# A change to a kernel

A Trainium2 kernel in raw Bass. Each change is traced through the code before it is run; then its result is given, and at the end why.

## The inputs

From the reference program:

~~~python
kernel_name = 'mk_seq_preln_d1_jaxref_r8_1b211a'
~~~

The reference program's inputs, by name, type and shape:

~~~text
L0_attn_out: float32 [8, 512, 128]
L0_attn_W_write: float32 [128, 128]
L0_attn_W_read: float32 [128, 128]
L0_attn_W_alpha: float32 [1, 128]
L0_attn_W_beta: float32 [1, 128]
L0_attn_A_log: float32 [1]
L0_attn_dt_bias: float32 [1]
L0_ffn_Wr: float32 [128, 8]
L0_ffn_br: float32 [8]
L0_ffn_W1: float32 [8, 128, 512]
L0_ffn_b1: float32 [8, 512]
L0_ffn_W2: float32 [8, 512, 128]
L0_ffn_b2: float32 [8, 128]
~~~

## The kernel

This version passes the check below. Parts that the changes do not touch are left out, as marked.

~~~python
from contextlib import ExitStack
import concourse.bass as bass
from concourse import mybir
P = 128
TILES = 4
LEVELS = 7
LN_EPS = 1e-5
TOP_P = 0.8
X_SCALE = 16.0
FAR = 1e30
RSQRT_SEED = float(0x5F3759DF)
ALU = mybir.AluOpType
# ... lines 13 to 19 left out
def preln_layer(nc, x_in, W_write, W_read, W_alpha, W_beta, A_log, dt_bias, Wr, br, W1, b1, W2, b2, out):
    B, T, D = x_in.shape
    E, _, F = W1.shape
    N = T // P
    H = B // TILES
    G = N * B
    FB = F // P
# ... lines 27 to 31 left out
    with ctx:
# ... lines 33 to 36 left out
        x_all = sb("x_all", [P, N, B, D])
# ... lines 38 to 41 left out
        w2p = sb("w2p", [P, 2, E, FB, D], F16)
# ... lines 43 to 60 left out
        after = sb("after", [P, P])
# ... lines 62 to 66 left out
        stats = sb("stats", [P, G, 6])
        mv = sb("mv", [P, G, 2])
        sc = {k: sb("sc_" + k, [P, G]) for k in
# ... lines 70 to 95 left out
        hp = [w1f[:, E // 2 * i:E // 2 * (i + 1), :].rearrange("p e f -> p (e f)").bitcast(F16).rearrange(
# ... lines 97 to 109 left out
        gates = [sb(f"gates{h}", [P, TILES, E]) for h in range(H)]
        gT = [sb(f"gT{h}", [E, TILES, P]) for h in range(H)]
        bank = [ctx.enter_context(nc.psum_tensor(f"bank{i}", [P, 512], F32)) for i in range(8)]
        tl = lambda b: bank[b][:, :].rearrange("p (t c) -> p t c", t=TILES)
# ... lines 114 to 116 left out
        ATT_FIRST = ((0, 1, 2), (4, 5, 6))
        PREP, UP, DOWN = 3, (4, 5), (6, 7)
# ... lines 119 to 122 left out
        PART = ((0, B), (B, G))
        x_landed = [sem(f"x_landed{n}") for n in range(N)]
# ... lines 125 to 131 left out
        stats_done = sem("stats_done")
        rk_made, rkT_ps, rkT_sb, z_ps = (sem(s) for s in ("rk_made", "rkT_ps", "rkT_sb", "z_ps"))
        exp_in, exp_out = sem("exp_in"), sem("exp_out")
        ld_ready, cum_ps, cols_ready = sem("ld_ready"), sem("cum_ps"), sem("cols_ready")
        base_ready = sem("base_ready")
        scale_ready, wmax_part, small_scaled = sem("scale_ready"), sem("wmax_part"), sem("small_scaled")
# ... lines 138 to 141 left out
        w1_hi, w1_lo, w2_hi, w2_lo = sem("w1_hi"), sem("w1_lo"), sem("w2_hi"), sem("w2_lo")
        m = {k: sem("moe_" + k) for k in
             ("link", "xn", "xnT_ps", "xhi", "xlo", "lg_ps", "lg", "e", "gate", "gT_ps", "gT", "b2_ps", "acc0",
              "up_ps", "hf", "hhi", "hlo", "dn_ps", "acc", "stored")}
        block = ctx.enter_context(nc.Block())
        def done(n, h, per=1, k=0):
            return n * (H * per) + (h * per + k + 1)
        def nth(n, per=1, k=0):
            return n * per + (k + 1)
        col = lambda t, n, h, i: t[:, bass.ds(n * B + (TILES * h + i), 1)]
        cols = lambda t, n, h: t[:, bass.ds(n * B + TILES * h, TILES)]
        bc = lambda a, w: a.unsqueeze(2).to_broadcast([P, TILES, w])
# ... lines 154 to 159 stand in the diff
        def _(sp):
            sp.dma_start(x_all[:, 0, :, :], x_v[0]).then_inc(x_landed[0], 16)
            for dst, src in ((wab[:, 0:1], W_alpha.rearrange("h d -> d h")), (wab[:, 1:2], W_beta.rearrange("h d -> d h")),
                             (alog[:, :], row(A_log).to_broadcast([P, 1])), (dtb[:, :], row(dt_bias).to_broadcast([P, 1])),
                             (wrf[:, :], Wr), (br_bc[:, :], row(br).to_broadcast([P, E]))):
                sp.dma_start(dst, src).then_inc(small_landed, 16)
            for n in range(1, N):
                sp.dma_start(x_all[:, n, :, :], x_v[n]).then_inc(x_landed[n], 16)
# ... lines 168 to 170 left out
            with sp.Fori(0, N) as n:
                for h in range(H):
                    sp.wait_ge(m["acc"], 2 + done(n, h, E, E - 1))
                    sp.dma_start(out_v[:, bass.ds(n, 1), TILES * h:TILES * h + TILES, :].rearrange("p a b d -> p (a b) d"),
                                 xg(n, h)).then_inc(m["stored"], 16)
            sp.wait_ge(m["stored"], 16 * N * H)
        @block.gpsimd
        def _(pool):
# ... lines 179 to 184 left out
            pool.affine_select(out=ident[:, :], in_=ident[:, :], compare_op=ALU.not_equal, fill=1.0, base=0,
# ... lines 186 to 224 left out
            def log_decays(n, h):
                for q in range(3):
                    ins = pool.tensor_tensor(ldU[h][:, q, :, :], upto[:, :].unsqueeze(1).to_broadcast([P, TILES, P]),
                                             bc(ldp[:, q, bass.ds(n * B + TILES * h, TILES)], P), ALU.mult)
                ins.then_inc(att[h]["ldU"], 1)
            def keys(n, h):
                a = att[h]
                pool.wait_ge(a["x1"], nth(n))
                pool.tensor_copy(wkx[h][:, :, :],
                                 rkT_all[:, TILES * h:TILES * h + TILES, bass.ds(n * P, P + 1)]).then_inc(a["wkx"], 1)
                log_decays(n, h)
            def first_level(n, h):
                a = att[h]
                pool.wait_ge(a["expB"], nth(n))
                pool.tensor_tensor(rkd[h][:, :, :], wkx[h][:, :, 1:P + 1], expB[h][:, :, :],
                                   ALU.mult).then_inc(a["rkd"], 1)
                pool.wait_ge(a["LT"], nth(n))
                pool.tensor_tensor(Tn[h][:, :, :], LT[h][:, :, :],
                                   join[:, 0, :].unsqueeze(1).to_broadcast([P, TILES, P]), ALU.mult).then_inc(a["tmp0"], 1)
                pool.wait_ge(a["tmp0"], nth(n))
                pool.tensor_tensor(XT[h][:, :, :], Tn[h][:, :, :],
                                   ident[:, :].unsqueeze(1).to_broadcast([P, TILES, P]), ALU.add).then_inc(a["XT0"], 1)
            pool.wait_ge(ld_ready, 3)
            log_decays(0, 1)
            for h in range(H):
# ... lines 250 to 264 stand in the diff
                     (b1r[:, :], b1.rearrange("e (c p) -> (e c) p", p=P))]
            assert len(small) == NSMALL - 6
            for dst, src in small:
# ... lines 268 to 274 left out
            act.activation(b1s[:, :, :].rearrange("p e c -> p (e c)"), bank[7][:, 0:E * FB], ACT.Copy).then_inc(b1T_sb, 1)
            def keep_rkT(n, h):
                act.wait_ge(rkT_ps, done(n, h))
                src = tl(TURN[h] if n == 0 else TURN[0])
                if n == 0:
# ... lines 280 to 291 stand in the diff
                act.activation(s2["u"][:, :, lo:hi], s2["n"][:, :, lo:hi], ACT.Exp).then_inc(act_link, 1)
                act.activation(sc["num"][:, lo:hi], sc["mb"][:, lo:hi], ACT.Exp).then_inc(exp_out, 1)
                act.wait_ge(act_link, 2 + p)
                act.activation(sc["la"][:, lo:hi], s2["u"][:, 0, lo:hi], ACT.Ln, bias=1.0).then_inc(exp_out, 1)
            def decays_exp(p):
                lo, hi = PART[p]
                act.wait_ge(cum_ps, 3 * p + 3)
                for k, name in enumerate(("dexp", "ced", "tail")):
                    act.activation(sc[name][:, lo:hi], sums(p, k, lo, hi), ACT.Exp).then_inc(exp_out, 1)
            for h in range(H):
                keep_rkT(0, h)
            gates_exp(0)
            decays_exp(0)
            act.wait_ge(cols_ready, 1)
            def scaled(dst, bk, name, n, h):
                for i in range(TILES):
                    ins = act.activation(dst[h][:, i, :], tl(bk)[:, i, :], ACT.Copy, scale=col(sc[name], n, h, i))
# ... lines 309 to 312 left out
            def att_expB(n, h, bk):
                act.wait_ge(att[h]["B_ps"], nth(n))
                act.activation(expB[h][:, :, :], tl(bk[0]), ACT.Exp).then_inc(att[h]["expB"], 1)
            def att_dec(n, h, bk):
                act.wait_ge(att[h]["D_ps"], nth(n))
                act.activation(dec[h][:, :, :], tl(bk[0]), ACT.Exp).then_inc(att[h]["dec"], 1)
# ... lines 319 to 321 left out
            def att_x0(n, h, bk):
                act.wait_ge(att[h]["X0_ps"], nth(n))
                act.activation(X[h][:, :, :], tl(bk[2]), ACT.Copy).then_inc(att[h]["X0"], 1)
            def att_xt(n, h, bk, k):
                act.wait_ge(att[h]["turn_ps"], nth(n, LEVELS - 2, k - 1))
                act.activation(XT[h][:, :, :], tl(bk[2]), ACT.Copy).then_inc(att[h]["XT"], 1)
            def att_vnew(n, h, bk):
                act.wait_ge(att[h]["VN_ps"], nth(n))
                scaled(vnew, bk[0], "beta", n, h).then_inc(att[h]["vnew"], 1)
# ... lines 331 to 340 stand in the diff
                    att_keys(n, h, bk)
                if u == 1:
                    att_expB(n, h, bk)
                if u == 3:
                    att_dec(n, h, bk)
                if u == 4:
                    att_v(n, h, bk)
                if u == 7:
# ... lines 349 to 354 stand in the diff
                    att_oT(n, h, bk)
            def prep_at(u, n, h):
                if u == 5:
                    act.wait_ge(m["xnT_ps"], done(n, h))
                    act.activation(xp[h][:, 0, :, :], tl(PREP), ACT.Copy, scale=X_SCALE).then_inc(m["xhi"], 1)
                if u == 10:
                    act.wait_ge(m["lg"], done(n, h))
                    act.activation(pe_[:, :, :], lg[:, :, :], ACT.Exp).then_inc(m["e"], 1)
                if u == 22:
# ... lines 364 to 370 stand in the diff
                    act.wait_ge(m["up_ps"], done(n, h, UNITS, u))
                    act.wait_ge(m["hlo"], done(n, h, UNITS, u))
                    act.activation(hf[u % 2], bank[UP[u % 2]][:, :], ACT.Relu, bias=b1s[:, e, c:c + 1]).then_inc(m["hf"], 1)
                    if c == 0:
                        act.wait_ge(m["dn_ps"], done(n, h, E, e))
                    act.activation(hp[e % 2][:, 0, c, :], bank[UP[u % 2]][:, :], ACT.Relu,
# ... lines 377 to 432 stand in the diff
            def link(ins):
                count[0] += 1
                ins.then_inc(dve_link, 1)
                dve.wait_ge(dve_link, count[0])
            def rsqrt(x, y, q, link):
                link(dve.tensor_scalar(y.bitcast(I32), x.bitcast(I32), -0.5, RSQRT_SEED, ALU.mult, ALU.add))
                for _ in range(3):
# ... lines 440 to 450 stand in the diff
                link(last)
            def norms(p):
                lo, hi = PART[p]
                mean, var = mv[:, lo:hi, 0], mv[:, lo:hi, 1]
                dve.tensor_scalar(s2["v"][:, 0, lo:hi], var, LN_EPS, None, ALU.add)
# ... lines 456 to 458 left out
                link(dve.scalar_tensor_tensor(sc["f"][:, lo:hi], rstd, 1e12, rn, ALU.mult, ALU.min))
                dve.tensor_scalar(sc["one"][:, lo:hi], rstd, 1.0, None, ALU.add)
                dve.scalar_tensor_tensor(sc["nmr"][:, lo:hi], mean, -1.0, rstd, ALU.mult, ALU.mult)
            def read_keys(n, h):
                if n > 0 or h > 0:
                    dve.wait_ge(rkT_ps, done(n - 1, h) if n else h)
                for i in range(TILES):
                    g = n * B + TILES * h + i
                    ins = dve.tensor_scalar(rk[h][:, i, :], x_all[:, n, TILES * h + i, :], mv[:, g, 0:1],
                                            sc["f"][:, g:g + 1], ALU.subtract, ALU.mult)
                ins.then_inc(rk_made, 1)
            def lengths(p):
                lo, hi = PART[p]
                s = sc["nrm"][:, lo:hi]
                link(dve.tensor_tensor(s, s2["v"][:, 1, lo:hi], s2["r"][:, 1, lo:hi], ALU.mult))
                link(dve.tensor_tensor(s, s, s2["r"][:, 0, lo:hi], ALU.mult))
                link(dve.tensor_scalar(s, s, 1e-12, None, ALU.max))
            def gates_in(p):
                lo, hi = PART[p]
                z, na = s2["z"][:, :, lo:hi], s2["n"][:, :, lo:hi]
                dve.wait_ge(z_ps, PART[p][1] // TILES)
                link(dve.tensor_tensor(z, zc(p, lo, hi), sc["nrm"][:, lo:hi].unsqueeze(1).to_broadcast([P, 2, hi - lo]), ALU.mult))
                dve.wait_ge(small_landed, 16 * NSMALL)
                link(dve.tensor_scalar(s2["z"][:, 0, lo:hi], s2["z"][:, 0, lo:hi], dtb[:, :], None, ALU.add))
                dve.scalar_tensor_tensor(na, z, -1.0, z, ALU.mult, ALU.min).then_inc(exp_in, 1)
                dve.tensor_scalar(sc["mb"][:, lo:hi], s2["z"][:, 1, lo:hi], 0.0, None, ALU.min).then_inc(exp_in, 1)
            def gates_out(p):
# ... lines 486 to 492 left out
                dve.tensor_scalar(s["ld"], s["la"], nega[:, :], None, ALU.mult).then_inc(ld_ready, 1)
                dve.tensor_scalar(ldp[:, 0, lo:hi], s["la"], nega[:, :], None, ALU.mult).then_inc(ld_ready, 1)
                dve.wait_ge(ld_ready, 3 * p + 2)
# ... lines 496 to 498 left out
                dve.nop().then_inc(ld_ready, 1)
# ... lines 500 to 502 left out
            def decays_out(p):
                lo, hi = PART[p]
                dve.wait_ge(exp_out, 5 * p + 5)
                dve.tensor_scalar(sc["ndexp"][:, lo:hi], sc["dexp"][:, lo:hi], -1.0, None, ALU.mult).then_inc(cols_ready, 1)
            W1_PIECES = E // 2
            def weight_max(i):
                e = 2 * (i % W1_PIECES)
                if i == 0:
                    dve.wait_ge(w1_landed, 16)
                if i == W1_PIECES:
                    dve.wait_ge(w2_landed, 16 * E)
                t = w1f[:, e:e + 2, :].rearrange("p e f -> p (e f)") if i < W1_PIECES else w2words[:, e * F:(e + 2) * F]
                dve.tensor_reduce(wmaxes[:, i:i + 1], t, AX_X, ALU.max, apply_absolute_value=True).then_inc(wmax_part, 1)
# ... lines 516 to 522 left out
            def weight_scales():
                dve.wait_ge(scale_ready, 2)
                link(dve.scalar_tensor_tensor(wmax[:, 4:5], wmax[:, 4:5], float(P), wmax[:, 7:8], ALU.mult, ALU.add))
                link(dve.tensor_scalar(wmax[:, 4:7], wmax[:, 4:7], 1e-30, None, ALU.max))
                link(dve.tensor_scalar(wmax[:, 4:7].bitcast(I32), wmax[:, 4:7].bitcast(I32), 0x7F800000, None, ALU.bitwise_and))
                link(dve.reciprocal(wmax[:, 4:7], wmax[:, 4:7]))
                link(dve.tensor_scalar(wmax[:, 4:5], wmax[:, 4:5], 2.0 ** 14 / X_SCALE, None, ALU.mult))
                link(dve.tensor_scalar(wmax[:, 5:7], wmax[:, 5:7], 2.0 ** 12, None, ALU.mult))
                dve.nop().then_inc(scale_ready, 1)
            def weight_small():
                b1c = b1s[:, :, :].rearrange("p e c -> p (e c)")
                dve.tensor_scalar(wmax[:, 0:1], wmax[:, 6:7], X_SCALE, None, ALU.mult)
                link(dve.scalar_tensor_tensor(wmax[:, 1:2], wmax[:, 4:5], X_SCALE, wmax[:, 5:6], ALU.mult, ALU.mult))
                link(dve.reciprocal(wmax[:, 0:2], wmax[:, 0:2]))
                dve.tensor_scalar(b1c, b1c, wmax[:, 4:5], X_SCALE, ALU.mult, ALU.mult).then_inc(small_scaled, 1)
                link(dve.tensor_scalar(wrp[:, 0, :], wrf[:, :], wmax[:, 6:7], None, ALU.mult))
                dve.scalar_tensor_tensor(wrp[:, 1, :], wrf[:, :], wmax[:, 6:7], wrp[:, 0, :], ALU.mult,
                                         ALU.subtract).then_inc(small_scaled, 1)
            def att_products(n, h, bk):
# ... lines 542 to 552 left out
            def att_r(n, h, bk):
                a = att[h]
                dve.wait_ge(a["WS_ps"], nth(n))
                dve.wait_ge(a["V"], nth(n))
                for i in range(TILES):
                    ins = dve.scalar_tensor_tensor(R[h][:, i, :], tl(bk[1])[:, i, :], col(sc["ndexp"], n, h, i),
                                                   V[h][:, i, :], ALU.mult, ALU.add)
                ins.then_inc(a["R"], 1)
            def att_tn(n, h, bk, k):
                a = att[h]
                dve.wait_ge(a["T_ps"], nth(n, LEVELS - 1, k - 1))
                dve.tensor_tensor(Tn[h][:, :, :], tl(bk[0]), join[:, k, :].unsqueeze(1).to_broadcast([P, TILES, P]),
                                  ALU.mult).then_inc(a["Tn"], 1)
            def att_x(n, h, bk, k):
                a = att[h]
                if k < LEVELS - 1:
                    dve.wait_ge(a["XC_ps"], nth(n, LEVELS - 2, k - 1))
                    dve.tensor_tensor(X[h][:, :, :], tl(bk[1]), X[h][:, :, :], ALU.add).then_inc(a["X"], 1)
                else:
                    dve.wait_ge(a["last_ps"], nth(n))
                    dve.tensor_tensor(XT[h][:, :, :], tl(bk[1]), XT[h][:, :, :], ALU.add).then_inc(a["A"], 1)
            def att_s(n, h, bk):
                a = att[h]
                dve.wait_ge(a["SN_ps"], nth(n))
                dve.wait_ge(a["OT_ps"], nth(n))
                for i in range(TILES):
                    ins = dve.scalar_tensor_tensor(S[h][:, i, :], S[h][:, i, :], col(sc["ced"], n, h, i),
                                                   tl(bk[1])[:, i, :], ALU.mult, ALU.add)
# ... lines 581 to 586 stand in the diff
                dve.scalar_tensor_tensor(w1p[:, 1, e, :], w1f[:, e, :], wmax[:, 4:5], w1p[:, 0, e, :], ALU.mult,
                                         ALU.subtract).then_inc(w1_lo, 1)
            def att_at(u, n, h):
                bk = ATT
                if u == 4:
                    att_products(n, h, bk)
                if u == 6:
                    att_r(n, h, bk)
                if u in T_AT:
                    att_tn(n, h, bk, T_AT.index(u) + 1)
                if u - 1 in T_AT:
                    att_x(n, h, bk, T_AT.index(u - 1) + 1)
                if u == 22:
                    att_s(n, h, bk)
                if u == 23:
                    att_x1(n, h, bk)
# ... lines 603 to 608 left out
            def prep_at(u, n, h):
# ... lines 610 to 648 left out
                if u == 6:
                    dve.wait_ge(m["xhi"], done(n, h))
                    dve.scalar_tensor_tensor(xp[h][:, 1, :, :], tl(PREP), X_SCALE, xp[h][:, 0, :, :], ALU.mult,
                                             ALU.subtract).then_inc(m["xlo"], 1)
                if u == 8:
                    dve.wait_ge(m["lg_ps"], done(n, h))
# ... lines 655 to 662 left out
                if u == 11:
                    dve.wait_ge(m["e"], done(n, h))
# ... lines 665 to 683 left out
                if u == 17:
                    prior()
                    mlink(dve.tensor_reduce(cumt[:, :, :], cmp1[:, :, :, :], AX_X, ALU.add))
# ... lines 687 to 696 left out
                if u == 21:
                    dve.wait_ge(m["gate"], done(n, h))
                    mlink(dve.tensor_scalar(gates[h][:, :, :], gate[h][:, :, :], wmax[:, 1:2], None, ALU.mult))
                if u == 26:
                    prior()
                    dve.wait_ge(m["b2_ps"], done(n, h))
                    dve.tensor_tensor(xg(n, h), tl(PREP), xg(n, h), ALU.add).then_inc(m["acc0"], 1)
# ... lines 704 to 722 stand in the diff
                        att_at(u, *attn)
                    dve.wait_ge(m["hf"], done(n, h, UNITS, u))
# ... lines 725 to 745 stand in the diff
                ins = dve.tensor_tensor(ldU[0][:, q, :, :], upto[:, :].unsqueeze(1).to_broadcast([P, TILES, P]),
# ... lines 747 to 785 stand in the diff
                between(k, 0)
# ... lines 787 to 819 stand in the diff
                pe.wait_ge(rk_made, done(n, h))
                if n > 0:
                    pe.wait_ge(rkT_sb, n * H + h)
                for i in range(TILES):
                    ins = pe.transpose(tl(TURN[h] if n == 0 else TURN[0])[:, i, :], rk[h][:, i, :], ident[:, :])
                ins.then_inc(rkT_ps, 1)
            def alpha_beta(n, h):
                pe.wait_ge(rkT_sb, done(n, h))
                for i in range(TILES):
                    g = n * B + TILES * h + i
                    ins = pe.matmul(bank[ZC[min(n, 1)]][:, 2 * g:2 * g + 2],
                                    rkT_all[:, TILES * h + i, n * P + 1:n * P + P + 1], wab[:, :], start=True, stop=True)
                ins.then_inc(z_ps, 1)
            def decay_sums(p):
                lo, hi = PART[p]
                pe.wait_ge(ld_ready, 3 * p + 1)
                for k, t in enumerate((upto, ones, after)):
                    pe.matmul(sums(p, k, lo, hi), t[:, :], sc["ld"][:, lo:hi], start=True, stop=True).then_inc(cum_ps, 1)
# ... lines 838 to 841 left out
            pe.transpose(bank[7][:, 0:E * FB], b1r[:, :], ident[0:E * FB, 0:E * FB]).then_inc(b1T_ps, 1)
            for h in range(H):
                turn_rk(0, h)
            for h in range(H):
                alpha_beta(0, h)
# ... lines 847 to 921 left out
            def att_vn(n, h, bk):
                a = att[h]
                pe.wait_ge(a["A"], nth(n))
                for i in range(TILES):
                    ins = pe.matmul(tl(bk[0])[:, i, :], XT[h][:, i, :], R[h][:, i, :], start=True, stop=True)
                ins.then_inc(a["VN_ps"], 1)
            def att_so(n, h, bk):
# ... lines 929 to 938 left out
            def att_o(n, h, bk):
# ... lines 940 to 944 left out
            def att_at(u, n, h):
                bk = ATT
                for at, stage in ((0, att_keys), (1, att_b), (2, att_gq), (3, att_d), (4, att_v), (5, att_ws), (7, att_x0),
                                  (20, att_vn), (21, att_so), (23, att_o)):
                    if u == at:
                        stage(n, h, bk)
                if u in T_AT:
                    att_t(n, h, bk, T_AT.index(u) + 1)
                if u in TURN_AT:
                    att_turn(n, h, bk, TURN_AT.index(u) + 1)
                if u - 1 in T_AT:
                    att_xc(n, h, bk, T_AT.index(u - 1) + 1)
            def prep_at(u, n, h):
                if u == 5:
                    pe.wait_ge(m["xn"], done(n, h))
                    for i in range(TILES):
                        ins = pe.transpose(tl(PREP)[:, i, :], xn[h][:, i, :], ident[:, :])
                    ins.then_inc(m["xnT_ps"], 1)
                if u == 7:
                    pe.wait_ge(m["xlo"], done(n, h))
# ... lines 965 to 970 left out
                if u == 22:
                    pe.wait_ge(m["gate"], done(n, h))
                    for i in range(TILES):
                        ins = pe.transpose(bank[PREP][0:E, i * P:(i + 1) * P], gate[h][:, i, :], ident[:, :])
                    ins.then_inc(m["gT_ps"], 1)
                if u == 24:
                    pe.wait_ge(m["gT"], done(n, h))
# ... lines 978 to 984 stand in the diff
                    pe.wait_ge(m["hhi"], done(n, h, UNITS, u))
                    for j, (a, w) in enumerate(((0, 0), (1, 0), (0, 1))):
# ... lines 987 to 1014 stand in the diff
            decay_sums(0)
            pe.wait_ge(consts, 1)
            pe.wait_ge(cols_ready, 1)
            for stage in (att_b, att_d, att_v, att_ws, att_x0):
# ... lines 1019 to 1042 stand in the diff
                    if k > 1:
                        att_turn(0, h, ATT_FIRST[h], k - 1)
                between(k, 0)
                for h in range(H):
# ... lines 1047 to 1074 stand in the diff
    import numpy as _np
    import concourse.bacc as _bacc
    from concourse import mybir as _mybir
    from concourse.bass_utils import run_bass_kernel_spmd as _run
# ... lines 1079 to 1089 left out
~~~

## The check

Each version is built for the chip and then run in the instruction-level simulator with its race detector on. The run must end, and the outputs must be finite and agree with the reference within bounds. A version can fail by a data race, a semaphore race, a deadlock, NaN or inf, wrong values, a read of memory that it has not written, or a refusal by the build. The simulator fills memory that was never written with NaN and refuses most reads of bytes that still belong to an earlier tile.

## Change 1, to the kernel above

~~~diff
--- before.py
+++ after.py
@@ -154,6 +154,9 @@
         xg = lambda n, h: x_all[:, bass.ds(n, 1), TILES * h:TILES * h + TILES, :].rearrange("p a b d -> p (a b) d")
         NSMALL = 10
         UNITS = E * FB
+        DOWN_LAG, GATHER_LAG = FB + 1, 2 * FB + 1
+        FIRST_ROUTER = ((7, 8), (9, 10, 11), (12, 13, 14), (15, 16, 17, 18), (19, 20, 21, 22), (23, 24, 25, 26))
+        LATER = {6: (0,), 7: (1,), 8: (2, 3), **{s + 5: (s,) for s in range(4, 27)}}
         T_AT = [6 + 2 * k for k in range(1, LEVELS)]
         TURN_AT = [t + 2 for t in T_AT[:-1]]
         @block.sync
@@ -250,15 +253,21 @@
                 first_level(0, h)
             pool.wait_ge(scale_ready, 1)
             pool.partition_all_reduce(wmax[:, 4:8], wmax[:, 0:4], P, RMAX).then_inc(scale_ready, 1)
+            KEYS_AFTER = 1
             for e in range(E):
                 pool.wait_ge(w2_hi, 2 * e + 2)
                 pool.tensor_tensor(w2p[:, 1, e, :, :], w2f[:, e, :, :], w2p[:, 0, e, :, :], ALU.subtract).then_inc(w2_lo, 1)
-            pool.wait_ge(rkT_sb, N * H)
-            pool.wait_ge(ld_ready, 6)
-            with pool.Fori(0, N - 1) as n:
-                for h in range(H):
-                    keys(n + 1, h)
-                    first_level(n + 1, h)
+                if e == KEYS_AFTER:
+                    pool.wait_ge(rkT_sb, N * H)
+                    pool.wait_ge(ld_ready, 6)
+                    keys(1, 0)
+            first_level(1, 0)
+            with pool.Fori(0, N - 2) as n:
+                for group in ((n + 1, 1), (n + 2, 0)):
+                    keys(*group)
+                    first_level(*group)
+            keys(N - 1, 1)
+            first_level(N - 1, 1)
         @block.scalar
         def _(act):
             small = [(wwf[:, :], W_write), (wof[:, :], W_read), (b2_sb[:, :], b2),
@@ -280,12 +289,9 @@
                     act.activation(wkx[h][:, :, 1:P + 1], src, ACT.Copy).then_inc(att[h]["wkx"], 1)
                 act.activation(rkT_all[:, TILES * h:TILES * h + TILES, n * P + 1:n * P + P + 1], src,
                                ACT.Copy).then_inc(rkT_sb, 1)
-            def base(n):
-                act.wait_ge(rk_made, done(n, H - 1))
-                for b in range(B):
-                    g = n * B + b
-                    act.activation(x_all[:, n, b, :], x_all[:, n, b, :], ACT.Identity, scale=sc["one"][:, g:g + 1],
-                                   bias=sc["nmr"][:, g:g + 1]).then_inc(base_ready, 1)
+            def base(n, h, i):
+                act.activation(xg(n, h)[:, i, :], xg(n, h)[:, i, :], ACT.Identity, scale=col(sc["one"], n, h, i),
+                               bias=col(sc["nmr"], n, h, i)).then_inc(base_ready, 1)
             def gates_exp(p):
                 lo, hi = PART[p]
                 act.wait_ge(exp_in, 2 * p + 2)
@@ -331,10 +337,12 @@
             def att_oT(n, h, bk):
                 act.wait_ge(att[h]["OT_ps"], nth(n))
                 act.activation(oT[h][:, :, :], tl(bk[2]), ACT.Copy).then_inc(att[h]["oT"], 1)
-            def split_high(e):
+            def high_1(e):
                 act.activation(w1p[:, 0, e, :], w1f[:, e, :], ACT.Copy, scale=wmax[:, 4:5]).then_inc(w1_hi, 1)
+            def high_2(e):
                 act.activation(w2p[:, 0, e, :, :], w2f[:, e, :, :], ACT.Copy, scale=wmax[:, 5:6]).then_inc(w2_hi, 1)
                 act.activation(w2f[:, e, :, :], w2f[:, e, :, :], ACT.Copy, scale=wmax[:, 5:6]).then_inc(w2_hi, 1)
+            BASE_AT = (9, 11, 13, 15)
             def att_at(u, n, h):
                 bk = ATT
                 if u == 0:
@@ -349,6 +357,8 @@
                     att_x0(n, h, bk)
                 if u in TURN_AT:
                     att_xt(n, h, bk, TURN_AT.index(u) + 1)
+                if u in BASE_AT:
+                    base(n, h, BASE_AT.index(u))
                 if u == 20:
                     att_vnew(n, h, bk)
                 if u == 21:
@@ -364,7 +374,7 @@
                     act.wait_ge(m["gT_ps"], done(n, h))
                     act.activation(gT[h][:, :, :], bank[PREP][0:E, :].rearrange("p (t c) -> p t c", t=TILES),
                                    ACT.Copy).then_inc(m["gT"], 1)
-            def slot(moe, prep, attn):
+            def slot(moe, prep, attn, before):
                 n, h = moe
                 for u in range(UNITS):
                     e, c = divmod(u, FB)
@@ -377,56 +387,64 @@
                                    bias=b1s[:, e, c:c + 1]).then_inc(m["hhi"], 1)
                     if attn:
                         att_at(u, *attn)
+                    if before is None:
+                        for stage in FIRST_ROUTER[u] if u < len(FIRST_ROUTER) else ():
+                            prep_at(stage, *moe)
                     if prep:
-                        prep_at(u, *prep)
+                        for stage in (u,) if before else LATER.get(u, ()):
+                            prep_at(stage, *prep)
             for stage in (att_keys, att_expB, att_dec, att_v, att_x0):
                 for h in range(H):
                     stage(0, h, ATT_FIRST[h])
-            base(0)
+            act.wait_ge(rk_made, H)
+            for h in range(H):
+                for i in range(TILES):
+                    base(0, h, i)
+            keep_rkT(1, 0)
             for k in range(1, LEVELS - 1):
                 for h in range(H):
                     att_xt(0, h, ATT_FIRST[h], k)
+                if k == 1:
+                    keep_rkT(1, 1)
+                    keep_rkT(2, 0)
                 if k == 2:
-                    keep_rkT(1, 0)
+                    keep_rkT(2, 1)
+                    keep_rkT(3, 0)
                 if k == 3:
-                    keep_rkT(1, 1)
+                    keep_rkT(3, 1)
                     act.wait_ge(scale_ready, 3)
                 if k == 4:
-                    keep_rkT(2, 0)
-                    split_high(0)
-                    keep_rkT(2, 1)
-                    split_high(1)
+                    high_1(0)
+                    gates_exp(1)
+                    high_1(1)
+                    high_1(2)
                 if k == 5:
-                    keep_rkT(3, 0)
-                    split_high(2)
-                    keep_rkT(3, 1)
-                    split_high(3)
+                    for e in range(3, 6):
+                        high_1(e)
+                    decays_exp(1)
             for h in range(H):
                 att_vnew(0, h, ATT_FIRST[h])
-            split_high(4)
-            for h in range(H):
+                if h == 0:
+                    high_1(6)
+                    high_1(7)
                 att_oT(0, h, ATT_FIRST[h])
-            split_high(5)
-            for u in range(UNITS):
-                if u == 5:
-                    split_high(6)
-                    split_high(7)
+            for e in range(4):
+                high_2(e)
+            for u in range(6):
                 prep_at(u, 0, 0)
-                if u == 5:
-                    gates_exp(1)
-                if u == 10:
-                    decays_exp(1)
-            for n in range(1, N):
-                base(n)
-            act.wait_ge(cols_ready, 2)
+            for e in range(4, E):
+                high_2(e)
             act.nop().then_inc(m["hhi"], 2)
             act.wait_ge(w1_lo, E)
-            act.wait_ge(w2_lo, E)
-            with act.Fori(0, N - 1) as n:
-                slot((n, 0), (n, 1), (n + 1, 0))
-                slot((n, 1), (n + 1, 0), (n + 1, 1))
-            slot((N - 1, 0), (N - 1, 1), None)
-            slot((N - 1, 1), None, None)
+            act.wait_ge(w2_lo, 2)
+            act.wait_ge(cols_ready, 2)
+            slot((0, 0), (0, 1), (1, 0), None)
+            with act.Fori(0, N - 2) as n:
+                slot((n, 1), (n + 1, 0), (n + 1, 1), (n, 0))
+                slot((n + 1, 0), (n + 1, 1), (n + 2, 0), (n, 1))
+            slot((N - 2, 1), (N - 1, 0), (N - 1, 1), (N - 2, 0))
+            slot((N - 1, 0), (N - 1, 1), None, (N - 2, 1))
+            slot((N - 1, 1), None, None, (N - 1, 0))
         @block.vector
         def _(dve):
             count = [0]
@@ -440,11 +458,11 @@
                     link(dve.scalar_tensor_tensor(q, y, -0.5, y, ALU.mult, ALU.mult))
                     link(dve.tensor_tensor(q, q, x, ALU.mult))
                     link(dve.scalar_tensor_tensor(y, q, 1.5, y, ALU.add, ALU.mult))
-            def statistics(p):
-                for n in range(PART[p][0] // B, PART[p][1] // B):
-                    dve.wait_ge(x_landed[n], 16)
-                    for b in range(B):
-                        dve.bn_stats(stats[:, n * B + b, :], x_all[:, n, b, :]).then_inc(stats_done, 1)
+            def statistics(n):
+                dve.wait_ge(x_landed[n], 16)
+                for b in range(B):
+                    dve.bn_stats(stats[:, n * B + b, :], x_all[:, n, b, :]).then_inc(stats_done, 1)
+            def moments(p):
                 dve.wait_ge(stats_done, PART[p][1])
                 for g in range(*PART[p]):
                     last = dve.bn_aggr(mv[:, g, :], stats[:, g, :])
@@ -581,6 +599,7 @@
                 ins.then_inc(a["S"], 1)
             def att_x1(n, h, bk):
                 dve.wait_ge(att[h]["O_ps"], nth(n))
+                dve.wait_ge(base_ready, done(n, h, TILES, TILES - 1))
                 dve.tensor_tensor(xg(n, h), tl(bk[0]), xg(n, h), ALU.add).then_inc(att[h]["x1"], 1)
             def split_low(e):
                 dve.wait_ge(w1_hi, e + 1)
@@ -704,19 +723,20 @@
                     assert cnt[0] <= LINKS
                     if cnt[0] < LINKS:
                         dve.nop().then_inc(m["link"], LINKS - cnt[0])
-            def slot(moe, prep, attn):
+            def gather(group, e, i):
+                n, h = group
+                if i == 0:
+                    dve.wait_ge(m["dn_ps"], 2 + done(n, h, E, e))
+                    if e == 0:
+                        dve.wait_ge(m["acc0"], done(n, h))
+                    else:
+                        dve.wait_ge(m["acc"], 2 + done(n, h, E, e - 1))
+                ins = dve.scalar_tensor_tensor(xg(n, h)[:, i, :], tl(DOWN[e % 2])[:, i, :], gates[h][:, i, e:e + 1],
+                                               xg(n, h)[:, i, :], ALU.mult, ALU.add)
+                if i == TILES - 1:
+                    ins.then_inc(m["acc"], 1)
+            def slot(moe, prep, attn, before):
                 n, h = moe
-                def gather(e, i):
-                    if i == 0:
-                        dve.wait_ge(m["dn_ps"], 2 + done(n, h, E, e))
-                        if e == 0:
-                            dve.wait_ge(m["acc0"], done(n, h))
-                        else:
-                            dve.wait_ge(m["acc"], 2 + done(n, h, E, e - 1))
-                    ins = dve.scalar_tensor_tensor(xg(n, h)[:, i, :], tl(DOWN[e % 2])[:, i, :], gates[h][:, i, e:e + 1],
-                                                   xg(n, h)[:, i, :], ALU.mult, ALU.add)
-                    if i == TILES - 1:
-                        ins.then_inc(m["acc"], 1)
                 for u in range(UNITS):
                     e, c = divmod(u, FB)
                     if attn:
@@ -725,21 +745,27 @@
                     dve.wait_ge(m["hhi"], 2 + done(n, h, UNITS, u))
                     dve.tensor_tensor(hp[e % 2][:, 1, c, :], hf[u % 2], hp[e % 2][:, 0, c, :],
                                       ALU.subtract).then_inc(m["hlo"], 1)
-                    if e >= 2:
-                        gather(e - 2, c)
+                    if u >= GATHER_LAG:
+                        gather(moe, *divmod(u - GATHER_LAG, TILES))
+                    elif before:
+                        gather(before, *divmod(UNITS + u - GATHER_LAG, TILES))
+                    if before is None:
+                        for stage in FIRST_ROUTER[u] if u < len(FIRST_ROUTER) else ():
+                            prep_at(stage, *moe)
                     if prep:
-                        prep_at(u, *prep)
-                for e in (E - 2, E - 1):
-                    for i in range(TILES):
-                        gather(e, i)
+                        for stage in (u,) if before else LATER.get(u, ()):
+                            prep_at(stage, *prep)
             for h in range(H):
                 dve.nop().then_inc(att[h]["x1"], 1)
             statistics(0)
+            moments(0)
             norms(0)
             for h in range(H):
                 read_keys(0, h)
             lengths(0)
+            statistics(1)
             gates_in(0)
+            statistics(2)
             gates_out(0)
             dve.wait_ge(tri_ready, 1)
             for q in range(3):
@@ -747,39 +773,43 @@
                                         bc(ldp[:, q, 0:TILES], P), ALU.mult)
             ins.then_inc(att[0]["ldU"], 1)
             decays_out(0)
-            statistics(1)
+            statistics(3)
+            moments(1)
             norms(1)
+            weight_max(0)
             dve.wait_ge(zero_done, 1 + H + H)
             for h in range(H):
                 dve.nop().then_inc(att[h]["S"], 1)
             def between(k, part):
-                if k <= 2:
-                    weight_max(4 * k - 4 + 2 * part)
-                    weight_max(4 * k - 3 + 2 * part)
-                if k == 3:
+                if k <= 3:
+                    read_keys(k, part)
+                    weight_max(2 * k + part)
+                if k == 4:
                     if part == 0:
                         weight_bounds()
-                    read_keys(1, part)
-                if k == 4 and part == 0:
-                    weight_scales()
-                if k == 4 and part == 1:
-                    weight_small()
-                    read_keys(2, 0)
+                        lengths(1)
+                    else:
+                        weight_scales()
                 if k == 5:
                     if part == 0:
-                        read_keys(2, 1)
+                        gates_in(1)
+                        weight_small()
                         split_low(0)
                     else:
-                        read_keys(3, 0)
                         split_low(1)
-                if k == 6 and part == 0:
-                    read_keys(3, 1)
-                    split_low(2)
-                if k == 6 and part == 1:
-                    split_low(3)
-            for stage in (att_products, att_r):
-                for h in range(H):
-                    stage(0, h, ATT_FIRST[h])
+                        split_low(2)
+                if k == 6:
+                    if part == 0:
+                        gates_out(1)
+                        split_low(3)
+                    else:
+                        split_low(4)
+                        split_low(5)
+            for h in range(H):
+                att_products(0, h, ATT_FIRST[h])
+            for h in range(H):
+                att_r(0, h, ATT_FIRST[h])
+            weight_max(1)
             for k in range(1, LEVELS):
                 for h in range(H):
                     att_tn(0, h, ATT_FIRST[h], k)
@@ -787,33 +817,28 @@
                 for h in range(H):
                     att_x(0, h, ATT_FIRST[h], k)
                 between(k, 1)
-            for h in range(H):
-                att_s(0, h, ATT_FIRST[h])
-            lengths(1)
-            split_low(4)
-            dve.wait_ge(base_ready, B)
-            for h in range(H):
-                att_x1(0, h, ATT_FIRST[h])
-            for u in range(UNITS):
-                if u == 5:
-                    gates_in(1)
-                    split_low(5)
-                if u == 7:
-                    split_low(6)
-                    split_low(7)
-                if u == 10:
-                    gates_out(1)
-                if u == 12:
-                    decays_out(1)
+            att_s(0, 0, ATT_FIRST[0])
+            decays_out(1)
+            att_x1(0, 0, ATT_FIRST[0])
+            split_low(6)
+            for u in range(4):
                 prep_at(u, 0, 0)
-            dve.wait_ge(base_ready, G)
+            att_s(0, 1, ATT_FIRST[1])
+            prep_at(4, 0, 0)
+            att_x1(0, 1, ATT_FIRST[1])
+            split_low(7)
+            prep_at(6, 0, 0)
             dve.nop().then_inc(m["hlo"], 2)
             dve.nop().then_inc(m["acc"], 2)
-            with dve.Fori(0, N - 1) as n:
-                slot((n, 0), (n, 1), (n + 1, 0))
-                slot((n, 1), (n + 1, 0), (n + 1, 1))
-            slot((N - 1, 0), (N - 1, 1), None)
-            slot((N - 1, 1), None, None)
+            slot((0, 0), (0, 1), (1, 0), None)
+            with dve.Fori(0, N - 2) as n:
+                slot((n, 1), (n + 1, 0), (n + 1, 1), (n, 0))
+                slot((n + 1, 0), (n + 1, 1), (n + 2, 0), (n, 1))
+            slot((N - 2, 1), (N - 1, 0), (N - 1, 1), (N - 2, 0))
+            slot((N - 1, 0), (N - 1, 1), None, (N - 2, 1))
+            slot((N - 1, 1), None, None, (N - 1, 0))
+            for q in range(UNITS - GATHER_LAG, UNITS):
+                gather((N - 1, 1), *divmod(q, TILES))
         @block.tensor
         def _(pe):
             def turn_rk(n, h):
@@ -978,7 +1003,19 @@
                     for i in range(TILES):
                         ins = pe.matmul(tl(PREP)[:, i, :], gT[h][:, i, :], b2_sb[:, :], start=True, stop=True)
                     ins.then_inc(m["b2_ps"], 1)
-            def slot(moe, prep, attn):
+            def down(group, e, i):
+                n, h = group
+                if i == 0:
+                    pe.wait_ge(m["hlo"], 2 + done(n, h, UNITS, e * FB + FB - 1))
+                    pe.wait_ge(m["acc"], done(n, h, E, e))
+                for c in range(FB):
+                    for j, (a, w) in enumerate(((0, 0), (0, 1), (1, 0))):
+                        ins = pe.matmul(tl(DOWN[e % 2])[:, i, :], hp[e % 2][:, a, c, i * P:(i + 1) * P],
+                                        w2p[:, w, e, c, :], start=(c == 0 and j == 0),
+                                        stop=(c == FB - 1 and j == 2))
+                if i == TILES - 1:
+                    ins.then_inc(m["dn_ps"], 1)
+            def slot(moe, prep, attn, before):
                 n, h = moe
                 def up(u):
                     e, c = divmod(u, FB)
@@ -987,28 +1024,23 @@
                         ins = pe.matmul(bank[UP[u % 2]][:, :], w1p[:, w, e, c * P:(c + 1) * P],
                                         xp[h][:, a, :, :].rearrange("p t c -> p (t c)"), start=(j == 0), stop=(j == 2))
                     ins.then_inc(m["up_ps"], 1)
-                def down(e, i):
-                    if i == 0:
-                        pe.wait_ge(m["hlo"], 2 + done(n, h, UNITS, e * FB + FB - 1))
-                        pe.wait_ge(m["acc"], done(n, h, E, e))
-                    for c in range(FB):
-                        for j, (a, w) in enumerate(((0, 0), (0, 1), (1, 0))):
-                            ins = pe.matmul(tl(DOWN[e % 2])[:, i, :], hp[e % 2][:, a, c, i * P:(i + 1) * P],
-                                            w2p[:, w, e, c, :], start=(c == 0 and j == 0),
-                                            stop=(c == FB - 1 and j == 2))
-                    if i == TILES - 1:
-                        ins.then_inc(m["dn_ps"], 1)
                 for u in range(UNITS):
                     e, c = divmod(u, FB)
                     up(u)
                     if attn:
                         att_at(u, *attn)
+                    if before is None:
+                        for stage in FIRST_ROUTER[u] if u < len(FIRST_ROUTER) else ():
+                            prep_at(stage, *moe)
                     if prep:
-                        prep_at(u, *prep)
-                    if e >= 1:
-                        down(e - 1, c)
-                for i in range(TILES):
-                    down(E - 1, i)
+                        for stage in (u,) if before else LATER.get(u, ()):
+                            prep_at(stage, *prep)
+                    if before is None and u == DOWN_LAG:
+                        pe.wait_ge(w2_lo, E)
+                    if u >= DOWN_LAG:
+                        down(moe, *divmod(u - DOWN_LAG, TILES))
+                    elif before:
+                        down(before, *divmod(UNITS + u - DOWN_LAG, TILES))
             for stage in (att_keys, att_gq):
                 for h in range(H):
                     stage(0, h, ATT_FIRST[h])
@@ -1019,24 +1051,27 @@
                 for h in range(H):
                     stage(0, h, ATT_FIRST[h])
             def between(k, part):
-                if (k, part) == (3, 1):
+                if (k, part) == (1, 1):
                     turn_rk(1, 0)
-                if (k, part) == (4, 0):
+                if (k, part) == (2, 0):
                     alpha_beta(1, 0)
                     turn_rk(1, 1)
-                if (k, part) == (4, 1):
+                if (k, part) == (2, 1):
                     alpha_beta(1, 1)
-                if (k, part) == (5, 0):
                     turn_rk(2, 0)
-                if (k, part) == (5, 1):
+                if (k, part) == (3, 0):
                     alpha_beta(2, 0)
                     turn_rk(2, 1)
-                if (k, part) == (6, 0):
+                if (k, part) == (3, 1):
                     alpha_beta(2, 1)
                     turn_rk(3, 0)
-                if (k, part) == (6, 1):
+                if (k, part) == (4, 0):
                     alpha_beta(3, 0)
                     turn_rk(3, 1)
+                if (k, part) == (4, 1):
+                    alpha_beta(3, 1)
+                if (k, part) == (6, 1):
+                    decay_sums(1)
             for k in range(1, LEVELS):
                 for h in range(H):
                     att_t(0, h, ATT_FIRST[h], k)
@@ -1047,28 +1082,25 @@
                     att_xc(0, h, ATT_FIRST[h], k)
                 between(k, 1)
             for h in range(H):
-                att_vn(0, h, ATT_FIRST[h])
-            alpha_beta(3, 1)
-            for stage in (att_so, att_o):
-                for h in range(H):
+                for stage in (att_vn, att_so, att_o):
                     stage(0, h, ATT_FIRST[h])
-            for u in range(UNITS):
-                if u == 5:
-                    pe.wait_ge(small_scaled, 2)
-                if u == 8:
-                    decay_sums(1)
-                prep_at(u, 0, 0)
+            pe.wait_ge(small_scaled, 2)
+            prep_at(5, 0, 0)
+            pe.wait_ge(m["xlo"], 1)
             for h in range(H):
                 pe.wait_ge(att[h]["x1"], 1 + nth(0))
             pe.wait_ge(w1_lo, E)
-            pe.wait_ge(w2_lo, E)
             pe.wait_ge(cols_ready, 2)
             pe.nop().then_inc(m["dn_ps"], 2)
-            with pe.Fori(0, N - 1) as n:
-                slot((n, 0), (n, 1), (n + 1, 0))
-                slot((n, 1), (n + 1, 0), (n + 1, 1))
-            slot((N - 1, 0), (N - 1, 1), None)
-            slot((N - 1, 1), None, None)
+            slot((0, 0), (0, 1), (1, 0), None)
+            with pe.Fori(0, N - 2) as n:
+                slot((n, 1), (n + 1, 0), (n + 1, 1), (n, 0))
+                slot((n + 1, 0), (n + 1, 1), (n + 2, 0), (n, 1))
+            slot((N - 2, 1), (N - 1, 0), (N - 1, 1), (N - 2, 0))
+            slot((N - 1, 0), (N - 1, 1), None, (N - 2, 1))
+            slot((N - 1, 1), None, None, (N - 1, 0))
+            for q in range(UNITS - DOWN_LAG, UNITS):
+                down((N - 1, 1), *divmod(q, TILES))
 _INS = ['L0_attn_out', 'L0_attn_W_write', 'L0_attn_W_read', 'L0_attn_W_alpha', 'L0_attn_W_beta', 'L0_attn_A_log',
         'L0_attn_dt_bias', 'L0_ffn_Wr', 'L0_ffn_br', 'L0_ffn_W1', 'L0_ffn_b1', 'L0_ffn_W2', 'L0_ffn_b2']
 def kernel(**inputs):
~~~

### Trace

1. Inventory, in diff order.
- Constants: `DOWN_LAG`, `GATHER_LAG`, `FIRST_ROUTER`, `LATER`.
- Pool: `keys(1, 0)` moves into the w2 loop after e=1; the later groups are regrouped around `Fori(0, N - 2)`.
- ACT: `base(n, h, i)` becomes per group and tile and moves into `att_at` at `BASE_AT`; `split_high` splits into `high_1` and `high_2`; the prologue is reordered; the slot wait drops to `w2_lo` 2.
- DVE: `statistics` splits from `moments`; `att_x1` waits on `base_ready`; `gather` lags into the next slot; `between` is reshuffled.
- PE: `down` lags into the next slot; `between` runs earlier; the `w2_lo` wait moves to unit 5.
- Buffers: x_all, hp, hf, gates, w1p, w2p, rk, rkT_all, xp. Banks: TURN, ZC, UP (4,5), DOWN (6,7), PREP 3.

2. Sizes. `ATT_FIRST` has two entries, so H=2 and B=8; `turn_rk(3, ...)` gives N=4, G=32. `split_low(7)` gives E=8. The old `gather(e - 2, c)` used c as a tile index, so FB=TILES=4. UNITS=32, DOWN_LAG=5, GATHER_LAG=9.

3. Slot schedule. Loop n=0 gives moe (0,1) with attn (1,1), then (1,0) with (2,0); n=1 gives (1,1)/(2,1), then (2,0)/(3,0); the tails are (2,1)/(3,1), (3,0), (3,1). Pool order is (1,0), (1,1),(2,0), (2,1),(3,0), (3,1), which matches. `prep` of (1,0) in slot (0,1) follows `att_x1(1,0)` at u=23 of slot (0,0).

4. Can the later `down` deadlock ACT? At unit 4e ACT waits `m["dn_ps"], done(n, h, E, e)`; with the pre-increment of 2 this means down e-2 is complete. `down(e-2, 3)` is issued at u = 4(e-2)+3+5 = 4e, after `up(4e)`, `att_at` and `prep_at` on PE. So does PE in unit 4e need something that ACT makes later in that unit? T_AT is 8,10,...,18 and TURN_AT 10,...,18. ACT's `att_xt(k)` at u follows PE's `att_turn(k)` at that u, and PE's `att_xc` consumes it one unit later. vnew (u=20) feeds `att_so` at 21. PE prep stage 24 needs ACT stage 22. The shifted stages at 12 (stage 7) and 29 (stage 24) also look back. The printed stages make no cycle.

5. Does hp survive? Units 0 to 4 of the next slot still run `down` of (before, 6, tile 3) and (before, 7). ACT writes hp[0] at u=0 only after down e=6 completes, and hp[1] at u=4 only after `down(before,7,3)`, also in unit 4. DVE's half waits for `hhi`, which follows that ACT wait. Closed.

6. DOWN banks. `down(e,0)` at u=4e+5 waits `acc >= done(e)`, so gather e-2 is complete; `gather(e-2,3)` falls at 4(e-2)+3+9 = 4e+4. `gather(e,0)` at 4e+9 waits for down e, which ends at 4e+8. At the end PE runs q=27..31 and DVE q=23..31; `down(7,0)` waits for gather e=5, whose last tile q=23 opens the DVE tail. The counts agree.

7. Is gates[h] overwritten before the lagged gather uses it? Slot (n,1) gathers (n,0) through u=8, while prep (n+1,0) writes gates[0] at stage 21, u=21. DVE issues both in that order, and between them waits `gate`, which its own stage 20 raises. In slot (0,0) prep (0,1) writes gates[1]. Safe.

8. First router. Unit 4 runs stages 19-22: PE stage 22 waits `gate` from DVE unit 4, which needs only hf and hhi of unit 4; ACT posts both before its own `gT_ps` wait. Unit 5 has stage 24 on PE and stage 26 on DVE, giving acc0 before the first gather at u=9. LATER covers stages 0..26 in order by u=31. PREP is reused at u=10 after `xn`, which DVE produces after acc0. Before `up(0)`, PE waits `xlo` 1.

9. `base_ready`. ACT issues base in order (0,0),(0,1),(1,0),..., four increments each. `done(n,h,4,3)` = 8n+4h+4, the running total. The old wait on `rk_made` for n>=1 is gone: does base overwrite x_all under `read_keys`? ACT's `keep_rkT(3, 1)` waits `rkT_ps` 8, and PE's `turn_rk` waits `rk_made` first, so all reads have completed. sc "one" and "nmr" precede `read_keys(1,0)` on DVE, and ACT also waits `cols_ready` 2. DVE reads at u=23 after base at 9..15.

10. Prologue keys. DVE makes rk for (1,0) at (1,0); PE turns it at (1,1); ACT keeps it before its `att_xt(1)`. `read_keys(2,0)` at (2,0) waits `rkT_ps` 3, done. ACT's k==1 `keep_rkT(2, 0)` needs PE (2,1), which needs XT(1), already issued. k==2 and k==3 repeat this: `keep_rkT(3,1)` needs PE (4,0), after `att_turn(3)`, which comes from X(3). Closed.

11. ACT blocks at k==3 for `scale_ready` 3, given at DVE (4,1). That needs XC_ps(4), hence XT(3), already issued. At k==4 `gates_exp(1)` waits `exp_in` 4 from DVE (5,0); DVE needs `z_ps` 8 from PE (4,1) and T_ps(5), neither of which needs later ACT work. `split_low(0)` needs only `high_1(0)`, ahead of `gates_exp(1)`.

12. `decays_exp(1)` waits `cum_ps` 6 from PE (6,1), which waits `ld_ready` 4 from DVE (6,0). `split_low(3)`..`(5)` need high_1 3..5, issued before that block. ACT then does vnew(0,0), high_1 6 and 7, oT(0,0), matching PE's per-head vn, so, o. `decays_out(1)` sees `exp_out` 10. No cycle.

13. Statistics. `moments(0)` waits 8 and `moments(1)` waits 32, after four passes of 8. weight_max covers 0; 1; then 2..7: eight pieces, each once.

14. Weights. Pool waits `w2_hi` 2e+2; ACT issues high_2 0..3, prep, 4..7. `keys(1,0)` needs `x1` 2, from DVE's `att_x1(0,0)`, which waits on no pool w2 work. PE waits `w2_lo` E before the first `down`. ACT starts slots at `w2_lo` 2: does hf lie over w2f? Its definition is left out; a wait of 2 would fit an overlay on experts 0 and 1. hp lies over w1f, and `w1_lo` E still guards it.

15. UP bank 4 was ATT_FIRST[1]; PE waits both `x1` counts before `up`. `decay_sums(1)` results are read before `decays_out(1)`, which precedes `xn` and hence the bank's reuse.

16. Weighing: the printed waits close every moved access that was followed. The riskiest access is the hp rewrite at unit 4e against the lagged `down`, closed by `act.wait_ge(m["dn_ps"], done(n, h, E, e))`. What remains is the hidden overlays behind the weakened `w2_lo` wait. The forecast is a pass.

Verdict before the run: it passes the check (chance of passing: 76 in 100).

### Result

The version passed the check.

## Why change 1 passed

A near version read memory that it had not written, or went out of bounds:

~~~text
RuntimeError: Attempt to read data for sbuf tensor xp0 (id: 96) accessed memory that's uninitialized
~~~

From that version to this one:

~~~diff
--- before.py
+++ after.py
@@ -1087,4 +1087,5 @@
             pe.wait_ge(small_scaled, 2)
             prep_at(5, 0, 0)
+            pe.wait_ge(m["xlo"], 1)
             for h in range(H):
                 pe.wait_ge(att[h]["x1"], 1 + nth(0))
~~~

The easiest place to break is the first `up(0)` on the tensor engine. In the kernel before the change, the loop `prep_at(u, 0, 0)` ran every router stage before the slots, so stage 7's `pe.wait_ge(m["xlo"], done(n, h))` came ahead of any read of `xp[0]`.

Change 1 keeps only `prep_at(5, 0, 0)` there. Stage 7 now comes from `FIRST_ROUTER[0] = (7, 8)`, which unit 0 runs after `up(u)`. That `up` reads both halves of `xp[h]`, with a = 0, 1, 0.

The other entry waits do not cover the low half. The vector engine issues `att_x1(0, 1, ...)`, then `split_low(7)`, then `prep_at(6, 0, 0)`, which writes `xp[0][:, 1]`. Both `x1` counts and `w1_lo` E can therefore be met before that write, and `cols_ready` 2 comes earlier still. The `hhi` wait is met by `act.nop().then_inc(m["hhi"], 2)`, which waits for nothing from stage 6.

`pe.wait_ge(m["xlo"], 1)` closes this. Stage 6 itself waits `xhi`, so it covers the high half too.

The near version lacks just that line, and its message names `xp0` as uninitialized. The half is not named; likely it is the low one. The rule, from the code and the check, is that a read of what another engine writes needs a wait that covers the write.

On a chip. No chip run of this version is shown, and a pass in the simulator leaves that open.

The trace in hindsight. Step 8 decided it, in its last words: "Before `up(0)`, PE waits `xlo` 1." It gave that access one clause and did not set out why the `x1`, `w1_lo` and `hhi` waits fall short; step 16 ranked the `hp` rewrite as riskier.



Step 14 left open whether `hf` overlays `w2f`, step 8 took the producer of `gate` as given, and step 15 took the bank of `decay_sums(1)` as given; all rest on left-out lines. The pass settles that none of these fails under this check, but not how the memory is laid out.

To carry over. When a prologue's stages move into a later loop, list the waits that left with them and check that each buffer the loop's first instruction reads is still waited for beforehand, by a wait that covers its last writer.
